# A change to a kernel

A Trainium2 kernel in raw Bass. Each change is traced through the code before it is run; then its result is given, and at the end why.

## The inputs

From the reference program:

~~~python
kernel_name = 'mk_seq_postln_d4_jaxref_r8_ac17f0'
~~~

The reference program's inputs, by name, type and shape:

~~~text
L0_attn_x: float32 [8, 256, 128]
L0_attn_ig_w: float32 [8, 16, 16]
L0_attn_ig_b: float32 [8, 16]
L0_attn_ag_w: float32 [8, 16, 16]
L0_attn_ag_b: float32 [8, 16]
L0_attn_a_param: float32 [128]
L0_ffn_wqkv: float32 [2, 128, 1536]
L0_ffn_q_scale: float32 [2, 64]
L0_ffn_k_scale: float32 [2, 64]
L0_ffn_wo: float32 [2, 512, 128]
L0_ffn_ln_g: float32 [2, 128]
L0_ffn_ln_b: float32 [2, 128]
L0_ffn_w1: float32 [2, 128, 682]
L0_ffn_b1: float32 [2, 682]
L0_ffn_w2: float32 [2, 341, 128]
L0_ffn_b2: float32 [2, 128]
L1_attn_W_in: float32 [128, 512]
L1_attn_conv_w: float32 [256, 1, 4]
L1_attn_conv_b: float32 [256]
L1_attn_W_xproj: float32 [256, 33]
L1_attn_w_dt: float32 [256]
L1_attn_b_dt: float32 [256]
L1_attn_A_log: float32 [256, 16]
L1_attn_D_param: float32 [256]
L1_attn_W_out: float32 [256, 128]
L1_ffn_w_router: float32 [128, 32]
L1_ffn_w_gate: float32 [32, 128, 128]
L1_ffn_w_up: float32 [32, 128, 128]
L1_ffn_w_down: float32 [32, 128, 128]
L2_attn_la_wqs: float32 [16, 128, 64]
L2_attn_la_wks: float32 [16, 128, 64]
L2_attn_la_wvs: float32 [16, 128, 64]
L2_attn_la_pw: float32 [1024, 128]
L2_attn_la_pb: float32 [128]
L2_attn_la_g: float32 [128]
L2_attn_la_b: float32 [128]
L2_attn_lf_w1: float32 [128, 512]
L2_attn_lf_b1: float32 [512]
L2_attn_lf_w2: float32 [512, 128]
L2_attn_lf_b2: float32 [128]
L2_attn_lf_g: float32 [128]
L2_attn_lf_b: float32 [128]
L2_attn_sa_wqs: float32 [16, 128, 64]
L2_attn_sa_wks: float32 [16, 128, 64]
L2_attn_sa_wvs: float32 [16, 128, 64]
L2_attn_sa_pw: float32 [1024, 128]
L2_attn_sa_pb: float32 [128]
L2_attn_sa_g: float32 [128]
L2_attn_sa_b: float32 [128]
L2_attn_pf_w1: float32 [128, 512]
L2_attn_pf_b1: float32 [512]
L2_attn_pf_w2: float32 [512, 128]
L2_attn_pf_b2: float32 [128]
L2_attn_pf_g: float32 [128]
L2_attn_pf_b: float32 [128]
L2_ffn_router_w: float32 [8, 128]
L2_ffn_rg: float32 [8, 128, 512]
L2_ffn_ru: float32 [8, 128, 512]
L2_ffn_rd: float32 [8, 512, 128]
L2_ffn_sg: float32 [128, 1024]
L2_ffn_su: float32 [128, 1024]
L2_ffn_sd: float32 [1024, 128]
L3_attn_w_qkv: float32 [128, 384]
L3_attn_w_o: float32 [128, 128]
L3_attn_log_xi: float32 [16]
L3_ffn_weight: float32 [128, 128]
L3_ffn_alpha: float32 [1]
L3_ffn_bias: float32 [128]
~~~

## The kernel

This version passes the check below. Parts that the changes do not touch are left out, as marked.

~~~python
from collections import namedtuple
from contextlib import ExitStack
import numpy as np
import concourse.bass as bass
from concourse import mybir
F32 = mybir.dt.float32
I32 = mybir.dt.int32
BF16 = mybir.dt.bfloat16
ALU = mybir.AluOpType
ACT = mybir.ActivationFunctionType
AX = mybir.AxisListType
P = 128
B, L, D = 8, 256, 128
T = B * L
NT = T // P
# ... lines 16 to 19 left out
WIN, LH, LDH = 64, 8, 64
# ... lines 21 to 25 left out
DIN, NS, NCONV = 2 * D, 16, 4
# ... lines 27 to 31 left out
AH, ADK, NL, DI = 16, 64, 32, 512
RH, RDH = 16, 8
# ... lines 34 to 36 left out
    def __init__(self, sem, per, past=0):
        self.sem, self.per, self.past = sem, per, past
    def at(self, i, c):
        return i * self.per + (self.past + c + 1)
# ... lines 41 to 48 left out
    sem = lambda name: net.for_good.enter_context(nc.semaphore(name))
    net.for_good = ExitStack()
    net.pools = ([sem(f"other_signal_{k}") for k in range(OTHER_SIGNALS)], net.pool)
    net.stage = 0
def open_stage(nc, net, spec):
    names = [word.split(":") for word in spec.split()]
    pool = net.pools[net.stage % 2]
    if net.stage == 0:
        engines = (nc.sync, nc.scalar, nc.vector, nc.gpsimd)
        for k in range(len(names)):
            engines[k % len(engines)].sem_inc(pool[k], 1)
        nc.all_engine_barrier()
    net.stage += 1
    return group(**{name: Signal(sem, int(per)) for sem, (name, per) in zip(pool, names, strict=False)})
# ... lines 63 to 66 left out
    for sem in pool:
        sp.sem_inc(sem, 1)
def tables():
    f = np.float32
    out = {"ident": np.eye(P, dtype=f), "ones": np.ones((P, P), f)}
    half = np.arange(0, LDH, 2).astype(f)
# ... lines 73 to 101 left out
    at, off = {}, 0
    for n, a in tables().items():
        at[n] = (off, a.shape[1])
# ... lines 105 to 107 left out
def norm_dve(dve, s, n, i, y, turned=True):
# ... lines 109 to 114 left out
        last = dve.bn_stats(n.st[:, t, :], y[:, t, :])
# ... lines 116 to 120 left out
        last = dve.bn_aggr(n.mv[:, t, :], n.st[:, t, :])
    last.then_inc(s.agg.sem, 1)
def norm_apply(dve, s, n, i, y, turned=True):
# ... lines 124 to 129 left out
        last = dve.tensor_scalar(n.xn[:, t, :], y[:, t, :], n.mv[:, t, 0:1], n.rstd[:, t:t + 1],
                                 ALU.subtract, ALU.mult)
# ... lines 132 to 148 left out
        last = pe.transpose(psT[:, t * P:(t + 1) * P], n.xn[:, t, :], n.ident)
# ... lines 150 to 154 left out
def norm_buffers(ctx, nc, net, keep=False, in_psum=True):
# ... lines 156 to 169 left out
def stage_recurrence(nc, net, io):
    net.locals, net.gated = [], []
    net.zero_ready = 16 * (SLOTS // 512)
    net.padded = nc.dram_tensor("padded", [SLOTS + 2 * T, ROW], F32, kind="Internal").ap()
    net.by_token = nc.dram_tensor("by_token", [2 * T + SLOTS, D], F32, kind="Internal").ap()
    G, W2 = 4, 2 * L
    with ExitStack() as ctx:
# ... lines 177 to 189 left out
        bank, ident = net.bank, net.tab("ident")
        cols = lambda g: slice(g * W2, (g + 1) * W2)
        seq = lambda b: slice(b * L, (b + 1) * L)
        tok = lambda g, t: slice(g * W2 + t * P, g * W2 + (t + 1) * P)
        TPG = W2 // P
        H, W = io["L0_attn_ig_w"].shape[0:2]
# ... lines 196 to 420 left out
HPG = 4
# ... lines 422 to 427 left out
def local_rooms(sb, sb16):
    CH, HB = INNER // P, LH // 2
    return group(hT=sb("hT", [P, 2, L]), qsb=sb("scales", [P, DEPTH, 2, LDH]), rope=sb("rope", [P, DEPTH, TPB, 4, LDH]),
                 sq=sb("squares", [P, 2, INNER]), rc=sb("rot_cos", [P, 2, INNER]), rs=sb("rot_sin", [P, 2, INNER]),
                 rot=sb("rotated", [P, 2, 4, INNER]), ss=sb("sum_sq", [P, 4, LH]), rn=sb("inv_norm", [P, 4, LH]),
                 qT=sb("qT", [P, 2, CH, L]), kT=sb("kT", [P, 2, CH, L]), q16=sb16("q16", [P, CH, L]), k16=sb16("k16", [P, CH, L]),
                 v=sb("v", [P, 2, 3, LH, LDH + 1]), top=sb("top", [P, TPB, 2, CH]), top16=sb16("top16", [P, TPB, 2, CH]),
                 top_parts=sb("top_parts", [P, TPB, 2, LDH]), top_row=sb16("minus_top", [P, L]), pick=sb16("pick", [P, CH]),
                 prob=sb("prob", [P, 4, 2 * L]), inv=sb("inv", [P, 4, HB]), o=sb("o", [P, TPB, INNER]), oT=sb("oT", [P, CH, L]))
def local_attention(net, s, r, l, src, dst, x_ready):
    CH, HF, HB = INNER // P, LDH // 2, LH // 2
    VW = LDH + 1
    hT, rope, sq, rc, rs, rot, ss, rn = r.hT, r.rope[:, l], r.sq, r.rc, r.rs, r.rot, r.ss, r.rn
    qT, kT, q16, k16, v, top, top16 = r.qT, r.kT, r.q16, r.k16, r.v, r.top, r.top16
    top_parts, top_row, pick, prob, inv, o, oT = r.top_parts, r.top_row, r.pick, r.prob, r.inv, r.o, r.oT
    bank, ident = [b[:, :] for b in net.bank], net.tab("ident")
    X, M, S, O = bank[0:2], bank[2:4], bank[4:6], bank[6:8]
    tab4 = net.tab("rope").rearrange("p (t c d) -> p t c d", t=TPB, c=4)
    heads = lambda ap: ap.rearrange("p (h d) -> p h d", d=LDH)
    over_heads = lambda ap: ap.unsqueeze(1).to_broadcast([P, LH, ap.shape[1]])
    row = lambda y: slice(LDH * y, LDH * (y + 1))
# ... lines 449 to 454 stand in the diff
        eng.tensor_tensor(rope[:, :, 2 * j, :], tab4[:, :, 2 * j, :], qb(scale), ALU.mult)
        eng.tensor_tensor(rope[:, :, 2 * j + 1, 0:HF], tab4[:, :, 2 * j + 1, 0:HF], qb(scale[:, HF:LDH]), ALU.mult)
        eng.tensor_tensor(rope[:, :, 2 * j + 1, HF:LDH], tab4[:, :, 2 * j + 1, HF:LDH], qb(scale[:, 0:HF]), ALU.mult).then_inc(s.tables.sem, 1)
# ... lines 458 to 465 left out
    def on_sync(sp):
        def middle(i, p):
            sp.wait_ge(s.v_ready.sem, s.v_ready.at(i, TPB))
            sp.dma_start(v[0:WIN, p, 2, :, :], v[WIN:P, p, 0, :, :]).then_inc(s.v_mid.sem, 16)
            sp.dma_start(v[WIN:P, p, 2, :, :], v[0:WIN, p, 1, :, :]).then_inc(s.v_mid.sem, 16)
# ... lines 471 to 473 left out
    def clear(pool):
# ... lines 475 to 477 left out
        pool.tensor_copy(pick[:, :], net.tab("pick2")).then_inc(s.clear.sem, 1)
# ... lines 479 to 483 left out
    def finish_early(pool, q):
        i, m = divmod(q, 4)
        pool.wait_ge(s.turned.sem, s.turned.at(i - 2, m + 1))
# ... lines 487 to 494 left out
        of = heads(rot[:, i, m, :])
        pool.tensor_tensor(of, of, rn[:, m, :].unsqueeze(2).to_broadcast([P, LH, LDH]), ALU.mult).then_inc(s.roped.sem, 1)
    def on_gpsimd(pool):
        def rotate(i, p, t, follows=True):
            if follows:
                pool.wait_ge(s.turned.sem, s.turned.at(i - 2, 2 * t + 2))
# ... lines 501 to 510 left out
            for m in (2 * t, 2 * t + 1):
                pool.wait_ge(s.added.sem, s.added.at(i, m + 1))
                of = heads(rot[:, p, m, :])
                pool.tensor_tensor(of, of, rn[:, m, :].unsqueeze(2).to_broadcast([P, LH, LDH]), ALU.mult).then_inc(s.roped.sem, 1)
# ... lines 515 to 519 left out
        if l == 0:
            for m in range(4):
                first_norms(m)
                if m == 1:
                    for k in range(2):
# ... lines 525 to 527 left out
                        pool.tensor_tensor(of, of, rn[:, k, :].unsqueeze(2).to_broadcast([P, LH, LDH]), ALU.mult).then_inc(s.roped.sem, 1)
# ... lines 529 to 540 left out
    def on_tensor(pe, mlp):
        w = net.wqkv[l]
        def project(i, p, m, to=None):
# ... lines 544 to 547 left out
        def values(i, p, t, to=X):
            pe.wait_ge(s.qkT.sem, s.qkT.at(i, t + 3))
            pe.matmul(to[t], hT[:, p, tok(t)], w[:, 2 * INNER:3 * INNER], start=True, stop=True).then_inc(s.v_ps.sem, 1)
        def turn(i, p, m, to=X):
            pe.wait_ge(s.roped.sem, s.roped.at(i, m + 1))
            for c in range(CH):
                last = pe.transpose(to[m % 2][:, tok(c)], rot[:, p, m, tok(c)], ident)
            last.then_inc(s.turned.sem, 1)
        def highest(i, t):
# ... lines 557 to 571 stand in the diff
                last = pe.transpose(M[0][:, tok(t)], top_parts[:, t, :, :].rearrange("p y w -> p (y w)"), ident)
            last.then_inc(s.top_ps.sem, 1)
        def shifted(i, p, r):
            if r == 0:
                pe.wait_ge(s.top_row.sem, s.top_row.at(i, 1))
            for y in range(2):
                pe.wait_ge(s.exped.sem, s.exped.at(i, r * (y + 1)))
                pe.matmul(S[y], net.ident16[:, :], net.lmask16[:, 0:L].unsqueeze(1).to_broadcast([P, 2, L]), start=True, stop=False)
            for e in range(2):
                c = 2 * r + e
                for y in range(2):
                    pe.matmul(S[y][:, e * L:(e + 1) * L], pick[row(y), c:c + 1].to_broadcast([LDH, P]), top_row[row(y), :], start=False, stop=False)
            for e in range(2):
                c = 2 * r + e
                for keys, queries in WINDOWS:
                    for y in range(2):
                        done = e == 1 and queries.stop == L
                        last = pe.matmul(S[y][:, e * L + queries.start:e * L + queries.stop], kT[row(y), p, c, keys], qT[row(y), p, c, queries],
# ... lines 590 to 620 left out
        def first_half(i, p):
            for j in range(2):
                pe.wait_ge(s.v_ready.sem, s.v_ready.at(i - 2, j + 1))
                project(i, p, j)
        def run(i, p, ahead, behind, mlp=None):
            shifted(i, p, 0)
            if mlp:
                pe.wait_ge(s.v_ready.sem, s.v_ready.at(B - 1, TPB))
# ... lines 629 to 634 left out
            if ahead:
                for j in range(2):
                    if ahead >= 2:
                        pe.wait_ge(s.sind.sem, s.sind.at(i + 2, j + 1))
                    else:
                        pe.wait_ge(s.v_ready.sem, s.v_ready.at(i, j + 1))
# ... lines 641 to 671 left out
        if l == 0:
# ... lines 673 to 694 left out
            pe.wait_ge(s.v_ready.sem, s.v_ready.at(0, 2))
        else:
# ... lines 697 to 711 left out
            pe.wait_ge(s.v_ready.sem, s.v_ready.at(0, 2))
# ... lines 713 to 725 left out
    def square(act, i, m, of=X):
# ... lines 727 to 734 left out
    def on_scalar(act, mlp):
        def copy_qk16(i, m, of=X):
            act.wait_ge(s.turned.sem, s.turned.at(i, m + 1))
            to = k16 if m % 2 else q16
            act.activation(to[:, :, tok(m // 2)], of[m % 2].rearrange("p (c t) -> p c t", t=P), ACT.Copy).then_inc(s.qk16.sem, 1)
        def copy_qkT(i, p, m, of=X):
# ... lines 741 to 745 left out
        def copy_v(i, p, t, of=X):
            act.wait_ge(s.v_ps.sem, s.v_ps.at(i, t + 1))
            act.activation(v[:, p, t, :, 0:LDH], heads(of[t]), ACT.Copy).then_inc(s.v_ready.sem, 1)
# ... lines 749 to 757 left out
        def top_row_act(i):
            act.wait_ge(s.top_ps.sem, s.top_ps.at(i, 1))
            act.activation(top_row[:, :], M[0][:, 0:L], ACT.Copy, scale=-1.0).then_inc(s.top_row.sem, 1)
        def run(i, p, ahead, behind, mlp=None):
# ... lines 762 to 789 left out
        if l == 0:
            act.wait_ge(s.clear.sem, s.clear.at(0, 1))
# ... lines 792 to 837 left out
        of = heads(bank_of[j])
# ... lines 839 to 848 left out
    def on_vector(dve, mlp):
        def highest(i, t):
            for y in range(2):
                dve.wait_ge(s.scored.sem, s.scored.at(i, 2 * t + y + 1))
                dve.tensor_reduce(top[:, t, y, :], M[y].rearrange("p (c k) -> p c k", c=CH), AX.X, ALU.max).then_inc(s.maxed.sem, 1)
# ... lines 854 to 860 left out
        def normalise(i, r):
            of = [O[t][:, 0:HB * VW].rearrange("p (h d) -> p h d", d=VW) for t in range(TPB)]
            for t in range(TPB):
# ... lines 864 to 868 left out
                half = o[:, t, r * HB * LDH:(r + 1) * HB * LDH]
# ... lines 870 to 874 left out
        def run(i, p, ahead, behind, mlp=None):
# ... lines 876 to 899 left out
        def scale(m):
# ... lines 901 to 904 left out
            dve.tensor_tensor(of, of, rn[:, m, :].unsqueeze(2).to_broadcast([P, LH, LDH]), ALU.mult).then_inc(s.roped.sem, 1)
# ... lines 906 to 941 left out
    return group(clear=clear, tables=tables, finish_early=finish_early, early_projection=early_projection, early_shift=early_shift, early_square=early_square,
                 early_rotation=early_rotation, on_sync=on_sync, on_gpsimd=on_gpsimd, on_tensor=on_tensor, on_scalar=on_scalar, on_vector=on_vector,
                 written=written)
# ... lines 945 to 966 left out
def gated_mlp(net, s, r, l, x, final, x_ready):
    C = len(HCH)
    hT, hn, xn, z, both, zn, gate, u, own, end = r.hT, r.hn, r.xn, r.z, r.both, r.zn, r.gate, r.u, r.own, r.end
# ... lines 970 to 974 left out
    tok = lambda t: slice(t * P, (t + 1) * P)
    tiles = lambda b: range(TPB * b, TPB * (b + 1))
    TURNS = range(-3, B + (4 if final else 1))
    real = lambda b: 0 <= b < B
    def clear(pool):
# ... lines 980 to 1085 left out
    def vector_turn(dve):
# ... lines 1087 to 1107 left out
        def add(b):
# ... lines 1109 to 1112 left out
            dst, old = (z[:, :], both[:, b % 2, :]) if final else (x[:, cols(b)], x[:, cols(b)])
# ... lines 1114 to 1141 left out
    return group(clear=clear, gpsimd_turn=gpsimd_turn, tensor_turn=tensor_turn, scalar_turn=scalar_turn, vector_turn=vector_turn,
                 written=written, banks_free=banks_free, TURNS=TURNS)
def first_layer(nc, net, io):
    with ExitStack() as ctx:
        sb = lambda name, shape: ctx.enter_context(nc.sbuf_tensor(net.name(name), shape, F32))
        sb16 = lambda name, shape: ctx.enter_context(nc.sbuf_tensor(net.name(name), shape, BF16))
# ... lines 1148 to 1248 left out
def stage_scan(nc, net, io, xc, sz):
    with ExitStack() as ctx:
# ... lines 1251 to 1255 left out
        CH, PAD = 4, NCONV - 1
# ... lines 1257 to 1272 left out
        bank, ident = net.bank, net.tab("ident")
        flat = lambda ap: ap.rearrange("p c t -> p (c t)")
        both = lambda ap: ap.unsqueeze(1).to_broadcast([P, 2, L])
# ... lines 1276 to 1290 left out
        tok = lambda t: slice(t * P, (t + 1) * P)
        tiles = lambda i: range(TPB * i, TPB * (i + 1))
        with nc.Block() as block:
# ... lines 1294 to 1463 left out
            def _(act):
# ... lines 1465 to 1521 left out
                def decay(n):
# ... lines 1523 to 1562 left out
            def _(dve):
# ... lines 1564 to 1578 left out
                def columns(k, of, bank_of):
                    dve.wait_ge(s.cc_ps.sem, s.cc_ps.at(0, k + 1))
                    wide = (of.stop - of.start) * NS
# ... lines 1582 to 1666 left out
def choose(dve, link, scores, iota, best, eq, index, hot, n):
    wide = lambda ap: ap.unsqueeze(2).to_broadcast([P, NT, n])
# ... lines 1669 to 1682 left out
def stage_switch_experts(nc, net, io):
    net.attentions, net.mlps = [], []
    with ExitStack() as ctx:
# ... lines 1686 to 1689 left out
        before, ones = (sb(k, [P, P], BF16) for k in ("before", "ones16"))
# ... lines 1691 to 1707 left out
        bank = net.bank
        logits = net.w_in[:, 0:NT * E1].rearrange("p (t e) -> p t e", e=E1)
        wide = lambda ap: ap.unsqueeze(2).to_broadcast([P, NT, E1])
# ... lines 1711 to 1721 left out
        turned = lambda m, j, c: y_flat[:, kept_at(m, j) + c * P:kept_at(m, j) + (c + 1) * P]
# ... lines 1723 to 1731 left out
        with nc.Block() as block:
            def fold(pe, m):
                row = lambda h: slice(ADK * (h % 2), ADK * (h % 2) + ADK)
# ... lines 1735 to 1742 left out
                for n in range(6, GROUPS):
# ... lines 1744 to 1749 left out
                    else:
                        half, odd = ((n - 6) % 2, (n - 6) // 2) if n < 10 else ((n - 11) // 2, (n - 11) % 2)
# ... lines 1752 to 1759 left out
            def copy_fold(act, m):
                for n in range(GROUPS):
# ... lines 1762 to 1767 left out
                    else:
                        half, odd = ((n - 6) % 2, (n - 6) // 2) if n < 10 else ((n - 11) // 2, (n - 11) % 2)
# ... lines 1770 to 1858 left out
            def _(dve):
                count = [0]
# ... lines 1861 to 1982 left out
    bank, ident = net.bank, net.tab("ident")
# ... lines 1984 to 1987 left out
        at = 5 * (k + 1) if first and k < 2 else 6 * k + 3 if k < K else 6 * (K - 1) + 4 + k - K
# ... lines 1989 to 2159 left out
    bank, ident = net.bank, net.tab("ident")
# ... lines 2161 to 2165 left out
    tok = lambda t: slice(t * P, (t + 1) * P)
    tiles = lambda b: range(TPB * b, TPB * (b + 1))
# ... lines 2168 to 2332 left out
def second_layer(nc, net, first, between, second, end):
    (w_la, mask_la, src_la, dst_la, load), (w_sa, mask_sa, src_sa, dst_sa, _) = first, second
    with ExitStack() as ctx:
        sb = lambda name, shape: ctx.enter_context(nc.sbuf_tensor(net.name(name), shape, F32))
        K, C = ATT_K, DI // P
        rooms = group(U=sb("U", [P, 2, AH, P]), Z=sb("Z", [P, AH, P]), xs=sb("xs", [P, K, P]), x_tok=sb("x_rows", [P, 2, D]),
                      S=sb("prob", [P, AH, NL]), A=sb("probT", [P, 2, AH * NL]), top=sb("top", [P, AH]), tot=sb("total", [P, AH]), inv=sb("inv", [P, AH]),
# ... lines 2340 to 2351 left out
        bank = net.bank
# ... lines 2353 to 2358 left out
        nothing = lambda eng: None
# ... lines 2360 to 2410 left out
def stage_mha(nc, net, w, mask, src, dst, load=()):
# ... lines 2412 to 2417 left out
def stage_top2_experts(nc, net, io):
    with ExitStack() as ctx:
# ... lines 2420 to 2425 left out
        before, ones = (sb(k, [P, P], BF16) for k in ("before", "ones16"))
# ... lines 2427 to 2437 left out
        both = with_id[:, :, :, :].rearrange("p k t w -> p (k t w)")[:, 0:2 * NT * D].rearrange("p (k t d) -> p k t d", k=2, t=NT)
# ... lines 2439 to 2452 left out
        bank = net.bank
        logits = logits_of(net).rearrange("p (t e) -> p t e", e=E2)
        wide = lambda ap: ap.unsqueeze(2).to_broadcast([P, NT, E2])
# ... lines 2456 to 2459 left out
        with nc.Block() as block:
# ... lines 2461 to 2471 left out
            def _(pe):
                pe.wait_ge(net.ld_w3, net.w3_ready)
                def count():
# ... lines 2475 to 2543 left out
            def _(act):
                def number_rows():
                    for half in range(2):
                        for c in range(2):
                            of = net.x_tok[:, half * T // 2:(half + 1) * T // 2].rearrange("p (t d) -> p t d", d=D)
                            act.activation(with_id[:, c, half * NT // 2:(half + 1) * NT // 2, 0:D], of, ACT.Copy).then_inc(s.with_id.sem, 1)
# ... lines 2550 to 2599 left out
            def _(dve):
                count = [0]
                def link(ins):
                    count[0] += 1
                    ins.then_inc(s.v.sem, 1)
                    dve.wait_ge(s.v.sem, s.v.at(0, count[0]))
# ... lines 2606 to 2722 left out
            def _(sp):
# ... lines 2724 to 2727 left out
                for half in stored:
                    sp.wait_ge(half, 16 * PER * E2 // 4)
# ... lines 2730 to 2738 left out
def decayed_attention_and_ternary(nc, net, io, out):
    with ExitStack() as ctx:
        sb = lambda name, shape: ctx.enter_context(nc.sbuf_tensor(net.name(name), shape, F32))
        sb16 = lambda name, shape: ctx.enter_context(nc.sbuf_tensor(net.name(name), shape, BF16))
        n = norm_buffers(ctx, nc, net)
        W, CH, HR = 32, RH // HPG, RDH // 2
        SPAN = L + P
        xi, rate = sb("xi", [P, RH]), sb("rate", [P, RH // 2])
        qk = sb("qk_wide", [P, TPB, 2, RH, W])
        prod = sb("prod", [P, 4, 8, 2, HR])
        q16, k16 = (sb16(k, [P, CH, L]) for k in ("q16", "k16"))
        v = sb("v", [P, 2, TPB, RH, W])
        free = net.moe_w[2][:, :, :].rearrange("p e f -> p (e f)").rearrange("p (k c t) -> p k c t", k=4, c=CH)
        qT, kT = [free[:, k] for k in (0, 1)], [free[:, k] for k in (2, 3)]
        top, top16 = sb("top", [P, TPB, HPG, CH]), sb16("top16", [P, TPB, HPG, CH])
        top_parts, top_row = sb("top_parts", [P, TPB, HPG, W]), sb16("minus_top", [P, SPAN])
        pick = sb16("pick", [P, CH])
        prob = sb("prob", [P, CH, HPG, SPAN])
        wide, inv = sb("out_wide", [P, CH, L]), sb("inv", [P, TPB, RH])
        o, oT = sb("o", [P, TPB, D]), sb("oT", [P, L])
        FEW = 3
        s = open_stage(nc, net, "clear:2 rate0:1 rate:1 decay:1 proj:2 v_ready:2 products:2 wide:2 turned:4 qk_first:2 qk_second:2 "
                       "cast:4 scored:12 maxed:12 top16:1 top_parts:1 top_ps:1 top_row:1 shifted:16 exped:16 causal:4 mixed:2 o_wide:2 o_ps:2 "
                       "row_inv:2 o_ready:2 oT_ps:1 oT_ready:1 " + NORM +
                       f" mag:1 mean_ps:1 limits:3 tern:1 wT_ps:1 wT:1 t_ps:{B} t_sum:{B} t_stats:{B} t_agg:{B} t_var:{B} t_rstd:{B} t_out:{FEW} t_last:{B - FEW}")
        above, below, mag, wT = (sb(k, [P, P]) for k in ("above", "below", "magnitude", "ternaryT"))
        abs_sum, delta, mdelta = sb("abs_sum", [P, 1]), sb("delta", [P, 1]), sb("minus_delta", [P, 1])
        t_st, t_mv, t_ve, t_rstd = sb("t_st", [P, NT, 6]), sb("t_mv", [P, NT, 2]), sb("t_ve", [P, NT]), sb("t_rstd", [P, NT])
        w, alpha, bias = ternary_inputs(net)
        bank, ident = [b[:, :] for b in net.bank], net.tab("ident")
        S, M, X = bank[0:4], bank[4:6], bank[6:8]
        y_bank, xnT_bank = X[0][:, 0:L], X[0][:, L:2 * L]
        first_tops = M + S
        top_bank = lambda i, u: M[u % 2] if i else first_tops[u % len(first_tops)]
        row = lambda y: slice(W * y, W * (y + 1))
        tok = lambda t: slice(t * P, (t + 1) * P)
# ... lines 2775 to 2780 stand in the diff
        TURN = [("k", 0), ("q", 0), ("k", 1), ("q", 1)]
        turn_bank = lambda m: X[1 - m % 2]
        copied = lambda i, m: (s.qk_first if m < 2 else s.qk_second).at(i, m % 2 + 1)
        copies = lambda m: (s.qk_first if m < 2 else s.qk_second).sem
        def runs(run):
            for i in range(B):
                run(i, i % 2, min(2, B - 1 - i), i > 0)
        with nc.Block() as block:
            @block.sync
            def _(sp):
                sp.dma_start(xi[:, :], io["L3_attn_log_xi"].partition_broadcast(P)).then_inc(net.ld_xi, 16)
                sp.dma_start(w, io["L3_ffn_weight"]).then_inc(net.ld_t, 16)
                sp.dma_start(alpha, io["L3_ffn_alpha"].partition_broadcast(P)).then_inc(net.ld_t, 16)
                sp.dma_start(bias, io["L3_ffn_bias"].partition_broadcast(P)).then_inc(net.ld_t, 16)
                each = B // 4
                for k in range(4):
# ... lines 2797 to 2803 left out
            def _(pool):
                def causal(i, c):
                    pool.wait_ge(s.exped.sem, s.exped.at(i, HPG * (c + 1)))
                    for at in (0, L):
                        of = prob[:, c, :, at:at + P]
                        last = pool.affine_select(of, of, [[0, HPG], [1, P]], ALU.is_ge, pool.to_reg(0.0), base=0, channel_multiplier=-1)
                    last.then_inc(s.causal.sem, 1)
                def cast(i, p, first=0):
                    pool.wait_ge(s.scored.sem, s.scored.at(i, 0))
# ... lines 2813 to 2826 left out
                pool.memset(qk[:, :, :, :, :], 0.0).then_inc(s.clear.sem, 1)
# ... lines 2828 to 2830 left out
                pool.tensor_copy(pick[:, :], net.tab("pick4")).then_inc(s.clear.sem, 1)
# ... lines 2832 to 2864 left out
            def _(pe):
                pe.wait_ge(net.ld_w3, net.w3_ready)
                def project(i, t):
                    pe.matmul(X[t][:, 0:3 * D], net.xT[:, i * L + t * P:i * L + (t + 1) * P], net.w_qkv3[:, :], start=True, stop=True).then_inc(s.proj.sem, 1)
                def taken(i):
                    pe.wait_ge(s.v_ready.sem, s.v_ready.at(i, TPB))
                    pe.wait_ge(s.products.sem, s.products.at(i, TPB))
                def turn(i, m):
                    which, t = TURN[m]
                    pe.wait_ge(s.wide.sem, s.wide.at(i, TPB))
                    if m >= 2:
                        pe.wait_ge(copies(m - 2), copied(i, m - 2))
                    for c in range(CH):
                        last = pe.transpose(turn_bank(m)[:, tok(c)], qk[:, t, "qk".index(which), HPG * c:HPG * (c + 1), :].rearrange("p h w -> p (h w)"), ident)
                    last.then_inc(s.turned.sem, 1)
                def free_top(i, u):
                    if i == 0:
                        if u >= len(first_tops):
                            pe.wait_ge(s.maxed.sem, s.maxed.at(0, u - len(first_tops) + 1))
                    elif u >= 2:
                        pe.wait_ge(s.maxed.sem, s.maxed.at(i, u - 1))
                    else:
# ... lines 2887 to 2909 stand in the diff
                def turn_top(i):
                    pe.wait_ge(s.top_parts.sem, s.top_parts.at(i, 1))
                    for k, t in enumerate((0, 1, 1)):
                        last = pe.transpose(M[0][:, tok(k)], top_parts[:, t, :, :].rearrange("p y w -> p (y w)"), ident)
                    last.then_inc(s.top_ps.sem, 1)
                def shifted(i, p, c):
                    if c == 0:
                        pe.wait_ge(s.top_row.sem, s.top_row.at(i, 1))
                    for y in range(HPG):
                        pe.wait_ge(s.exped.sem, s.exped.at(i, HPG * (c - 1) + y + 1 if c else 0))
                        pe.matmul(S[y][:, 0:SPAN], pick[row(y), c:c + 1].to_broadcast([W, P]), top_row[row(y), :], start=True, stop=False)
                    for y in range(HPG):
                        pe.matmul(S[y][:, 0:L], kT[p][row(y), c, 0:P], qT[p][row(y), c, :], start=False, stop=False)
                    for y in range(HPG):
                        pe.matmul(S[y][:, L:SPAN], kT[p][row(y), c, P:L], qT[p][row(y), c, P:L], start=False, stop=True)\
                            .then_inc(s.shifted.sem, 1)
                def mix(i, p, half):
                    pe.wait_ge(s.causal.sem, s.causal.at(i, 2 * (half + 1)))
# ... lines 2928 to 2951 left out
                def mean():
                    pe.wait_ge(s.mag.sem, s.mag.at(0, 1))
                    pe.wait_ge(s.maxed.sem, s.maxed.at(B - 1, 12))
                    pe.matmul(M[1][:, 0:1], net.tab("ones"), abs_sum[:, :], start=True, stop=True).then_inc(s.mean_ps.sem, 1)
                def turn_weights():
                    pe.wait_ge(s.tern.sem, s.tern.at(0, 1))
                    pe.transpose(M[1][:, P:2 * P], above[:, :], ident).then_inc(s.wT_ps.sem, 1)
# ... lines 2959 to 2969 left out
                def run(i, p, ahead, behind):
                    if not ahead:
                        mean()
                    turn_top(i)
                    shifted(i, p, 0)
# ... lines 2975 to 2988 stand in the diff
                    if not ahead:
                        ternary(0)
                        ternary(1)
                    if ahead:
                        turn(i + 1, 0)
                        if behind:
                            pe.wait_ge(s.oT_ready.sem, s.oT_ready.at(i - 1, 1))
                        turn(i + 1, 1)
# ... lines 2997 to 3002 stand in the diff
                        ternary(3)
# ... lines 3004 to 3011 stand in the diff
                        score_top(i + 1, 4, 5)
                        mask_top(i + 1, 4, 5)
                    else:
                        ternary(4)
                    shifted(i, p, 3)
                    if ahead:
                        score_top(i + 1, 6, 7)
                    if ahead:
                        mask_top(i + 1, 6, 7)
# ... lines 3021 to 3025 left out
                    if ahead:
                        score_top(i + 1, 8, 9)
                        mask_top(i + 1, 8, 9)
                    pe.wait_ge(s.o_wide.sem, s.o_wide.at(i, 1))
                    mix(i, p, 1)
                    if ahead:
                        score_top(i + 1, 10, 11)
                        mask_top(i + 1, 10, 11)
# ... lines 3034 to 3041 left out
                for t in ORDER:
                    project(0, t)
# ... lines 3044 to 3053 stand in the diff
                for t in ORDER:
                    project(1, t)
# ... lines 3056 to 3064 left out
            def _(act):
                act.wait_ge(net.ld_xi, 16)
                act.activation(xi[:, :], xi[:, :], ACT.Exp, scale=-1.0).then_inc(s.rate0.sem, 1)
                act.wait_ge(s.clear.sem, s.clear.at(0, 2))
                def take(i, p, t):
                    act.wait_ge(s.turned.sem, s.turned.at(i, 0))
                    act.wait_ge(s.proj.sem, s.proj.at(i, ORDER.index(t) + 1))
# ... lines 3072 to 3075 left out
                    act.activation(v[:, p, t, :, 0:RDH], X[t][:, 2 * D:3 * D].rearrange("p (h d) -> p h d", d=RDH), ACT.Copy)\
                        .then_inc(s.v_ready.sem, 1)
                def copy_qk(i, p, m):
                    which, t = TURN[m]
                    act.wait_ge(s.turned.sem, s.turned.at(i, m + 1))
                    to = kT[p] if which == "k" else qT[p]
                    act.activation(to[:, :, tok(t)], turn_bank(m).rearrange("p (c t) -> p c t", t=P), ACT.Copy).then_inc(s.qk_second.sem, 1)
                def top_row_act(i):
                    act.wait_ge(s.top_ps.sem, s.top_ps.at(i, 1))
                    act.activation(top_row[:, :], M[0][:, 0:SPAN], ACT.Copy, scale=-1.0).then_inc(s.top_row.sem, 1)
                def exp(i, c, first=0, end=HPG):
                    for y in range(first, end):
                        act.wait_ge(s.shifted.sem, s.shifted.at(i, HPG * c + y + 1))
                        act.activation(prob[:, c, y, :], S[y][:, 0:SPAN], ACT.Exp, scale=RDH ** -0.5)\
                            .then_inc(s.exped.sem, 1)
                def copy_wide(i, half):
                    act.wait_ge(s.mixed.sem, s.mixed.at(i, half + 1))
                    act.wait_ge(s.o_ps.sem, s.o_ps.at(i, 0))
                    act.activation(wide[:, 2 * half:2 * half + 2, :], X[1].rearrange("p (c t) -> p c t", c=2), ACT.Copy).then_inc(s.o_wide.sem, 1)
# ... lines 3095 to 3131 left out
            def _(dve):
                dve.wait_ge(s.rate0.sem, s.rate0.at(0, 1))
                dve.tensor_scalar(rate[:, :], xi[:, 1:RH:2], RDH ** 0.5, None, ALU.mult).then_inc(s.rate.sem, 1)
                dve.wait_ge(s.rate.sem, s.rate.at(0, 1))
                dve.wait_ge(s.clear.sem, s.clear.at(0, 1))
# ... lines 3137 to 3142 left out
                last.then_inc(s.decay.sem, 1)
                dve.wait_ge(s.decay.sem, s.decay.at(0, 1))
                y_tok = y_bank.rearrange("p (t d) -> p t d", d=D)
                def rotate(i):
                    dve.wait_ge(s.turned.sem, s.turned.at(i, 0))
                    for k, t in enumerate(ORDER):
                        dve.wait_ge(s.v_ready.sem, s.v_ready.at(i, k + 1))
                        dve.wait_ge(s.wide.sem, s.wide.at(i, k))
# ... lines 3151 to 3156 left out
                        dve.tensor_tensor(prod[:, 3, :, :, :], od, cos, ALU.mult).then_inc(s.products.sem, 1)
                        dve.wait_ge(s.products.sem, s.products.at(i, k + 1))
                        dst = qk[:, t, :, :, 0:RDH].rearrange("p j h (e x) -> p (j h) e x", x=2).rearrange("p (g y) e x -> p g y e x", y=HPG)
                        dve.tensor_tensor(dst[:, :, 2:4, :, 0], prod[:, 0, :, :, :], prod[:, 1, :, :, :], ALU.subtract)
                        dve.tensor_tensor(dst[:, :, 2:4, :, 1], prod[:, 2, :, :, :], prod[:, 3, :, :, :], ALU.add).then_inc(s.wide.sem, 1)
                def copy_first(i, p):
                    for m in range(2):
                        which, t = TURN[m]
                        dve.wait_ge(s.turned.sem, s.turned.at(i, m + 1))
                        to = kT[p] if which == "k" else qT[p]
                        dve.tensor_copy(to[:, :, tok(t)], turn_bank(m).rearrange("p (c t) -> p c t", t=P)).then_inc(s.qk_first.sem, 1)
                def highest(i, u):
                    dve.wait_ge(s.scored.sem, s.scored.at(i, u + 1))
                    if u < HPG:
                        to, count = top[:, 0, u, :], CH
                    else:
                        y, half = (u - HPG) % HPG, (u - HPG) // HPG
                        to, count = top[:, 1, y, 2 * half:2 * half + 2], 2
                    dve.tensor_reduce(to, top_bank(i, u).rearrange("p (c k) -> p c k", c=count), AX.X, ALU.max).then_inc(s.maxed.sem, 1)
# ... lines 3176 to 3182 left out
                def normalise(i):
# ... lines 3184 to 3188 left out
                    for t in range(TPB):
                        dve.wait_ge(s.row_inv.sem, s.row_inv.at(i, t + 1))
                        dve.tensor_tensor(o[:, t, :].rearrange("p (h d) -> p h d", d=RDH), of[t][:, :, 0:RDH],
                                          inv[:, t, :].unsqueeze(2).to_broadcast([P, RH, RDH]), ALU.mult).then_inc(s.o_ready.sem, 1)
                def weights():
# ... lines 3194 to 3196 left out
                    dve.tensor_scalar(mdelta[:, :], M[1][:, 0:1], 1.0 / (D * D), -0.7, ALU.mult, ALU.mult).then_inc(s.limits.sem, 1)
# ... lines 3198 to 3205 left out
                    dve.tensor_tensor(wT[:, :], M[1][:, P:2 * P], ident, ALU.add).then_inc(s.wT.sem, 1)
# ... lines 3207 to 3270 left out
def network(nc, io, out):
    at, width = table_layout()
    with ExitStack() as ctx:
        sb = lambda name, shape: ctx.enter_context(nc.sbuf_tensor(name, shape, F32))
        net = Shared()
        net.count = 0
# ... lines 3277 to 3279 left out
        net.name = name
        net.tabs = sb("tabs", [P, width])
        net.tab = lambda n: net.tabs[:, at[n][0]:at[n][0] + at[n][1]]
        net.xT, net.x_tok = sb("xT", [P, T]), sb("x_tok", [P, T])
        net.neghalf, net.eps = sb("neghalf", [P, 64]), sb("eps", [P, 64])
        net.ident16, net.lmask16, net.cmask16 = (ctx.enter_context(nc.sbuf_tensor(k, [P, w], BF16)) for k, w in (
            ("ident16", P), ("lmask16", L + P), ("cmask16", L + P)))
        net.pick16 = ctx.enter_context(nc.sbuf_tensor("pick16", [P, PART], BF16))
        net.bank = [ctx.enter_context(nc.psum_tensor(f"bank{k}", [P, 512], F32)) for k in range(8)]
        sem = lambda name: ctx.enter_context(nc.semaphore(name))
        net.ld_x, net.ld_w, net.ld_moe, net.ld_a, net.out_done = (sem(n) for n in ("ld_x", "ld_w", "ld_moe", "ld_a", "out_done"))
        net.pool = [sem(f"stage_signal_{k}") for k in range(60)]
        net.loads_sp, net.loads_moe = [], []
        net.ld_s, net.ld_s_count = sem("ld_s"), 0
        net.xw = sb("x_work", [P, T])
# ... lines 3295 to 3304 left out
        net.small = lambda key, l: small[key, l][:, :]
        net.w_in, net.w_out, net.w_xproj = sb("w_in", [P, 2 * DIN]), sb("w_out", [P, 2, D]), sb("w_xproj", [P, 2, XP])
        net.conv_w, net.conv_b, net.w_dt = sb("conv_w", [P, 2, NCONV]), sb("conv_b", [P, 2]), sb("w_dt", [1, DIN])
        net.b_dt, net.a_log, net.d_par = sb("b_dt", [P, 2]), sb("a_log", [P, 2, NS]), sb("d_par", [P, 2])
# ... lines 3309 to 3315 left out
        net.w_router = sb("w_router", [P, E1])
        net.loads_sp.append((net.w_router[:, :], io["L1_ffn_w_router"]))
        net.moe_w = [sb(f"moe_w{k}", [P, E1, P]) for k in range(3)]
        net.loads_moe = [(net.moe_w[k][:, :, :], io[nm].rearrange("e h f -> h e f"))
                         for k, nm in enumerate(("L1_ffn_w_gate", "L1_ffn_w_up", "L1_ffn_w_down"))]
        net.moved, net.stored, net.fetched, net.rows_in, net.zeroed = (sem(k) for k in ("moved", "stored", "fetched", "rows_in", "zeroed"))
        net.slots = [nc.dram_tensor(f"slots{k}", [SLOTS + (k + 1) * T, D], F32, kind="Internal").ap() for k in range(2)]
# ... lines 3323 to 3372 left out
def second_weights(nc, net, io, scope):
    sb = lambda name, shape: scope.enter_context(nc.sbuf_tensor(name, shape, F32))
    col = lambda ap: ap.rearrange("(c p) -> p c", p=P)
    row = lambda ap: ap.rearrange("(o d) -> o d", o=1)
# ... lines 3377 to 3433 left out
~~~

## The check

Each version is built for the chip and then run in the instruction-level simulator with its race detector on. The run must end, and the outputs must be finite and agree with the reference within bounds. A version can fail by a data race, a semaphore race, a deadlock, NaN or inf, wrong values, a read of memory that it has not written, or a refusal by the build. The simulator fills memory that was never written with NaN and refuses most reads of bytes that still belong to an earlier tile. The race detector takes semaphore waits and drains, with what follows from them, as order. Queue order serves between TensorE's matmuls and transposes, except in the row-tile case below; on another engine it does not order a compute instruction's write after an earlier compute instruction's read, whatever the distance. It also counts as data races, when nothing orders them, two engines on one PSUM bank and 32-partition quadrant, reads included; two matmuls from different row tiles of one tiling mode into one bank and quadrant; and two Pool instructions in which different Q7 cores both read or both write the same 16 partitions, the cores being counted from each operand's start partition. A wait on an engine's compute instruction covers its earlier compute instructions. Most reads of SBUF or PSUM bytes last written under another tensor's name are refused, padding included.

## Change 1, to the kernel above

~~~diff
--- before.py
+++ after.py
@@ -449,6 +449,7 @@
     tok = lambda t: slice(t * P, (t + 1) * P)
     WINDOWS = ((slice(0, P), slice(0, P)), (slice(WIN, WIN + P), slice(P, P + WIN)), (slice(P, L), slice(P + WIN, L)))
     mask_of = lambda t: net.lmask16[:, tok(t)]
+    BLOCKS = [(slice(a, a + WIN), slice(b, b + WIN)) for a, b in ((0, 0), (WIN, WIN), (WIN, 0), (0, WIN))]
     def table(eng, j):
         qb = lambda x: x.unsqueeze(1).to_broadcast([P, TPB, x.shape[1]])
         scale = r.qsb[:, l, j, :]
@@ -557,15 +558,17 @@
             pe.wait_ge(s.qk16.sem, s.qk16.at(i, 2 * t + 2))
             if t == 1:
                 pe.wait_ge(s.maxed.sem, s.maxed.at(i, 2))
-            for y in range(2):
-                pe.matmul(M[y], mask_of(t), net.ident16[:, :].unsqueeze(1).to_broadcast([P, CH, P]), start=True, stop=False)
             for c in range(CH):
                 for keys, queries in WINDOWS[t:2 * t + 1]:
                     at = slice(queries.start - t * P, queries.stop - t * P)
                     for y in range(2):
-                        last = pe.matmul(M[y][at, tok(c)], q16[row(y), c, queries], k16[row(y), c, keys], start=False, stop=(c == CH - 1))
-                        if c == CH - 1 and queries.stop == (t + 1) * P:
-                            last.then_inc(s.scored.sem, 1)
+                        pe.matmul(M[y][at, tok(c)], q16[row(y), c, queries], k16[row(y), c, keys], start=(c == 0), stop=False)
+            for y in range(2):
+                by_chunk = M[y].rearrange("p (c k) -> p c k", c=CH)
+                for keys, queries in BLOCKS:
+                    last = pe.matmul(by_chunk[queries, :, keys], mask_of(t)[keys, queries],
+                                     net.ident16[keys, keys].unsqueeze(1).to_broadcast([WIN, CH, WIN]), start=False, stop=True)
+                last.then_inc(s.scored.sem, 1)
         def turn_top(i):
             pe.wait_ge(s.top_parts.sem, s.top_parts.at(i, 1))
             for t in range(TPB):
@@ -2775,6 +2778,7 @@
         tiles = lambda k: net.tab(k).rearrange("p (t k) -> p t k", t=TPB)
         rcos, rsin = tiles("rcos"), tiles("rsin")
         diagonal = net.cmask16[:, 0:P]
+        low, high = slice(0, WIN), slice(WIN, P)
         t_bank = lambda k: M[(k + 1) % 2][:, 0:L]
         tern_tiles = lambda k: range(TPB * k, TPB * (k + 1))
         ORDER = (1, 0)
@@ -2887,23 +2891,22 @@
                         pe.wait_ge(s.top_row.sem, s.top_row.at(i, 0))
                 def mask_top(i, *us):
                     for u in us:
-                        old = u < HPG
-                        if old:
-                            free_top(i, u)
-                        to = top_bank(i, u).rearrange("p (c k) -> p c k", c=CH if old else 2)[:, :, 0:P] if old else top_bank(i, u).rearrange("p (c k) -> p c k", c=2)[:, :, P:L]
-                        last = pe.matmul(to, diagonal, net.ident16[:, :].unsqueeze(1).to_broadcast([P, to.shape[1], P]), start=old, stop=not old)
-                        if not old:
-                            last.then_inc(s.scored.sem, 1)
+                        count = CH if u < HPG else 2
+                        by_chunk = top_bank(i, u).rearrange("p (c k) -> p c k", c=count)
+                        by_chunk = by_chunk if u < HPG else by_chunk[:, :, P:L]
+                        for keys, queries in ((low, low), (high, high), (high, low)):
+                            last = pe.matmul(by_chunk[queries, :, keys], diagonal[keys, queries],
+                                             net.ident16[keys, keys].unsqueeze(1).to_broadcast([WIN, count, WIN]), start=False, stop=True)
+                        last.then_inc(s.scored.sem, 1)
                 def score_top(i, *us):
                     for u in us:
                         to = top_bank(i, u)
                         pe.wait_ge(s.cast.sem, s.cast.at(i, 2 if u < HPG else 4))
+                        free_top(i, u)
                         if u < HPG:
                             for c in range(CH):
-                                last = pe.matmul(to[:, tok(c)], q16[row(u), c, 0:P], k16[row(u), c, 0:P], start=False, stop=(c == CH - 1))
-                            last.then_inc(s.scored.sem, 1)
+                                pe.matmul(to[:, tok(c)], q16[row(u), c, 0:P], k16[row(u), c, 0:P], start=(c == 0), stop=False)
                         else:
-                            free_top(i, u)
                             y, half = (u - HPG) % HPG, (u - HPG) // HPG
                             for e in range(2):
                                 pe.matmul(to[:, e * L:(e + 1) * L], q16[row(y), 2 * half + e, P:L], k16[row(y), 2 * half + e, :], start=(e == 0), stop=False)
@@ -2975,14 +2978,11 @@
                     if not ahead:
                         turn_weights()
                     if ahead:
-                        mask_top(i + 1, 0)
                         taken(i + 1)
                     if behind:
                         if not ahead:
                             pe.wait_ge(s.x_updated.sem, s.x_updated.at(i - 1, 0))
                         by_token(i - 1)
-                    if ahead:
-                        mask_top(i + 1, 1)
                     shifted(i, p, 1)
                     if behind:
                         turn_output(i - 1)
@@ -2997,6 +2997,7 @@
                     shifted(i, p, 2)
                     if ahead:
                         score_top(i + 1, 0, 1)
+                        mask_top(i + 1, 0, 1)
                     else:
                         ternary(2)
                     if not ahead:
@@ -3004,8 +3005,8 @@
                     if ahead:
                         turn(i + 1, 2)
                         turn(i + 1, 3)
+                        score_top(i + 1, 2, 3)
                         mask_top(i + 1, 2, 3)
-                        score_top(i + 1, 2, 3)
                         pe.wait_ge(copies(2), copied(i + 1, 2))
                     mix(i, p, 0)
                     if ahead:
@@ -3044,10 +3045,7 @@
                 taken(0)
                 for m in range(4):
                     turn(0, m)
-                for u in range(0, HPG, 2):
-                    mask_top(0, u, u + 1)
-                    score_top(0, u, u + 1)
-                for u in range(HPG, 12, 2):
+                for u in range(0, 12, 2):
                     score_top(0, u, u + 1)
                     mask_top(0, u, u + 1)
                 pe.wait_ge(copies(3), copied(0, 3))
~~~

### Trace

1. Hunks in the diff's order.
- `BLOCKS`: four 64×64 (keys, queries) pairs, (0,0), (64,64), (64,0), (0,64).
- `highest` of `local_attention`: the opening mask matmul into `M[y]` (banks 2, 3) goes; the score matmuls take `start=(c == 0)`; four block-mask matmuls per `y` follow and carry `s.scored`.
- `low, high`: slices 0:64 and 64:128.
- `mask_top`: three block matmuls with `start=False`, the last incrementing `s.scored`; `score_top` calls `free_top` for every `u` and uses `start=(c == 0)` for `u < HPG`.
- `run`: the early `mask_top(i + 1, 0)` and `mask_top(i + 1, 1)` go; masks follow the scores for `u` = 0 to 3.
- Prologue: one loop over `range(0, 12, 2)`, scores before masks.

2. Shapes. `LH * LDH` = 512 and `project` writes `INNER` columns of `w` into one bank, so `INNER` is taken as 512 and `CH` = 4; `TPB` = L/P = 2. `by_chunk` is [128, 4, 128]. A block has the stationary `mask_of(t)[keys, queries]` of [64, 64], the moving `ident16[keys, keys]` broadcast to [64, 4, 64], and the output `by_chunk[queries, :, keys]` of [64, 4, 64]. Both SBUF operands start at `keys.start`, the output at `queries.start`, each 0 or 64. The Trainium skill, "TensorE: Matmul & The Clock Gate", puts the row position at the operands' start partition and the column position at the output's, at 0, 32, 64 or 96. All four blocks satisfy this; operands are bf16 in SBUF, output fp32 within one bank.

3. Values of the local mask. The old matmul gave out[q, c, k] = sum over j of mask[j, q] · ident[j, k] = mask[k, q]. A block gives mask[k, q] for k in `keys`, q in `queries`, and the four blocks cover all 128×128. `lmask16` and `ident16` are read under the same names and ranges as before, so nothing unwritten enters.

4. Written bits in `highest`. At t = 0, `WINDOWS[0:1]` is one window, `at` = 0:128. For c = 0 `start=True` clears bank `M[y]` on all four quadrants; c = 1 to 3 overwrite columns 128:512; the masks then add. At t = 1, `WINDOWS[1:3]` gives `at` = 0:64 (queries 128:192) and `at` = 64:128 (queries 192:256). Both start at c = 0. Does the second start clear the first? The Trainium skill, "PSUM — Partial Sum Buffer", says a start clears the bank only on the quadrants the matmul writes: quadrants 0, 1 for the first and 2, 3 for the second. They are disjoint, so the sums are score plus mask in both halves.

5. Semaphore `s.scored` in the local stage. Before: one increment per `y`, at c = 3 and the window ending at (t+1)·128, two per `t`. After: one per `y` on the last block, two per `t`. The DVE waits `s.scored.at(i, 2 * t + y + 1)`, values 1, 2, 3, 4 within a trip, in the order y = 0, y = 1. MATMULs complete in program order, so each increment covers its bank's scores. The count is unchanged. The waits on `s.qk16` and `s.maxed` still stand ahead of the first write into `M`.

6. Neighbours of the new block matmuls on TensorE. For `y` = 0, bank 2, the writes in order are:
- block 1, keys 0:64, queries 0:64: row tile 0, quadrants 0, 1, columns c·128+0:64;
- block 2, keys 64:128, queries 64:128: row tile 64, quadrants 2, 3;
- block 3, keys 64:128, queries 0:64: row tile 64, quadrants 0, 1, columns c·128+64:128;
- block 4, keys 0:64, queries 64:128: row tile 0, quadrants 2, 3.
All four are K = 64, M = 64, one tiling mode. Block 1 and block 3 write bank 2, quadrants 0 and 1, from row tiles 0 and 64. Block 2 and block 4 write quadrants 2 and 3 from row tiles 64 and 0. Does anything order them? The loop `for keys, queries in BLOCKS:` holds only `pe.matmul`; the single `last.then_inc(s.scored.sem, 1)` comes after the fourth block, and TensorE has no `wait_ge` inside. One matmul stands between the members of each pair, but it is no wait or drain. The check gives queue order no force across row tiles and counts two such matmuls into one bank and quadrant as a data race; the PSUM page adds that disjoint columns of a bank and quadrant still collide. This holds for the first call, t = 0, y = 0.

7. Scores against masks at t = 1. The scores into `M[y]` use `q16[row(y), ...]` with K = 64 and 64 queries, row tile 64·y, also a 64×64 mode. For y = 0 the last score into quadrants 2, 3 of bank 2 is from row tile 0, and block 2 follows from row tile 64 into the same quadrants with no wait. In the old code the mask was one K = 128 matmul and each bank took scores from a single row tile `row(y)`, so this second conflict is new as well.

8. The decayed stage, `mask_top`. (low, low) is row tile 0 into quadrants 0, 1; (high, high) is row tile 64 into quadrants 2, 3; (high, low) is row tile 64 into quadrants 0, 1. The first and third share bank `top_bank(i, u)` and quadrants 0, 1 from different row tiles, with no wait in the loop: the same conflict, first at u = 0 in bank 4. The omitted block (keys low, queries high) is harmless only if `cmask16` is zero there; the table's lines are left out.

9. Flags and waits of the decayed stage. For u < 4, `start=(c == 0)` clears the bank on 128 partitions, the four chunks fill 512 columns, and the mask adds. `s.scored` takes one increment per `u` in the order 0 to 11, twelve a trip as `scored:12` states. `free_top(i, u)` now precedes the first score: for i = 0, u = 6 waits `maxed.at(0, 1)` for bank `first_tops[0]`; for i = 3, u = 2 waits `maxed.at(3, 1)` for `M[0]`; for u < 2 the printed wait is `top_row.at(i, 0)`. The removed early `mask_top` calls carried only `free_top`, which is now met later at `score_top(i + 1, 0, 1)`; a later wait on the previous trip's `top_row` makes no cycle. Part of `free_top` is left out.

10. Weighing. Shapes, flags and counts close in steps 2 to 5 and 9, so the build should accept the kernel and no hang is expected. The row-tile conflict of step 6 does not depend on the schedule and arises in the first layer's first `highest`, ahead of those in steps 7 and 8. The forecast is a data race on a PSUM bank and quadrant, between blocks 1 and 3 in bank 2.

Verdict before the run: it fails with a data race (chance of passing: 6 in 100).

### Result

The version failed with a data race.

~~~text
PsumBankConflict: PSUM bank conflict (core 0): PE WRITE(bank2) and the earlier PE WRITE(bank2) both use PSUM bank 2, partitions 0-31, and nothing orders them: the earlier instruction is PE instruction #97 and engine PE is only synchronized with PE instructions through #87. PSUM collision: two Tensor Engine matmuls from different row tiles (stationary operands at SBUF partitions 0 and 64, tiling mode 64x64) write the same PSUM bank quadrant (partitions 0-63 and 0-63) without ordering. The PE array runs different row tiles of one tiling mode concurrently; on trn2 this is NRT error 1004 (PSUM_COLLISION) at 4 or more fp32 columns per matmul and silently wrong sums at 1-2 columns.
Prior Instruction I-1258 :  PE Matmult out=[dt.float32@bank2_set:[[512, 64], [128, 4], [1, 64]]] in=[dt.bfloat16@ident16_set:[[128, 64], [0, 4], [1, 64]], dt.bfloat16@lmask16_set:[[384, 64], [1, 64]]] start_tensor_calc=False stop_tensor_calc=True tile_size=(64, 64) tile_position=(0, 0) 
Current Instruction I-1260 :  PE Matmult out=[dt.float32@bank2_set+64:[[512, 64], [128, 4], [1, 64]]] in=[dt.bfloat16@ident16_set+8256:[[128, 64], [0, 4], [1, 64]], dt.bfloat16@lmask16_set+24576:[[384, 64], [1, 64]]] start_tensor_calc=False stop_tensor_calc=True tile_size=(64, 64) tile_position=(64, 0) 
~~~

## Trying a fix

Step 6 found it: I-1258 is block 1 at tile_position (0, 0), I-1260 block 3 at (64, 0), both on bank2, partitions 0-63. Steps 7 and 8 name the siblings. Contracting all 128 rows gives every mask block row tile 0.

~~~diff
--- before.py
+++ after.py
@@ -567,6 +567,6 @@
                 by_chunk = M[y].rearrange("p (c k) -> p c k", c=CH)
                 for keys, queries in BLOCKS:
-                    last = pe.matmul(by_chunk[queries, :, keys], mask_of(t)[keys, queries],
-                                     net.ident16[keys, keys].unsqueeze(1).to_broadcast([WIN, CH, WIN]), start=False, stop=True)
+                    last = pe.matmul(by_chunk[queries, :, keys], mask_of(t)[:, queries],
+                                     net.ident16[:, keys].unsqueeze(1).to_broadcast([P, CH, WIN]), start=False, stop=True)
                 last.then_inc(s.scored.sem, 1)
         def turn_top(i):
@@ -2896,6 +2896,6 @@
                         by_chunk = by_chunk if u < HPG else by_chunk[:, :, P:L]
                         for keys, queries in ((low, low), (high, high), (high, low)):
-                            last = pe.matmul(by_chunk[queries, :, keys], diagonal[keys, queries],
-                                             net.ident16[keys, keys].unsqueeze(1).to_broadcast([WIN, count, WIN]), start=False, stop=True)
+                            last = pe.matmul(by_chunk[queries, :, keys], diagonal[:, queries],
+                                             net.ident16[:, keys].unsqueeze(1).to_broadcast([P, count, WIN]), start=False, stop=True)
                         last.then_inc(s.scored.sem, 1)
                 def score_top(i, *us):
~~~

Each block still yields mask[k, q], since the identity columns select the same keys. All blocks now share row tile 0 in a 128x64 mode, while the scores use 64x64, 64x128 or 32x128, so no pair of one mode differs in row tile without a wait. Counts and written bits stay. The remaining risks are the acceptance of the 128x64 mode and the omitted block of `cmask16`, which is likely zero. A pass is expected. Chance of passing: 85 in 100.

The patched version stopped with an error in the simulator.

~~~text
RuntimeError: I-1260: start=False matmul into bank2 outside an open accumulation group in that PSUM bank (none started, already stopped, or the data belongs to another group): missing start=True?
~~~

### A second try, on top of the first

The run got past the first message: no row-tile conflict is reported, but the first patch left another fault that it had hidden. The instruction count is unchanged, so I-1260 is still block 3 of `BLOCKS`, keys 64:128 and queries 0:64. At t = 0, y = 0 the score with c = 0 opens the group in bank2. Block 1 then writes partitions 0-63 with `stop=True` and closes it there. Block 2 passes, since partitions 64-127 are still open. Block 3 returns to partitions 0-63 with `start=False` and finds the group stopped. Block 4 would meet the same after block 2. In `mask_top`, (high, low) follows (low, low) in the same way. The stop belongs on the last block of each query half only; a new start would clear the written bits and lose sums.

~~~diff
--- before.py
+++ after.py
@@ -568,5 +568,5 @@
                 for keys, queries in BLOCKS:
                     last = pe.matmul(by_chunk[queries, :, keys], mask_of(t)[:, queries],
-                                     net.ident16[:, keys].unsqueeze(1).to_broadcast([P, CH, WIN]), start=False, stop=True)
+                                     net.ident16[:, keys].unsqueeze(1).to_broadcast([P, CH, WIN]), start=False, stop=(keys != queries))
                 last.then_inc(s.scored.sem, 1)
         def turn_top(i):
@@ -2897,5 +2897,5 @@
                         for keys, queries in ((low, low), (high, high), (high, low)):
                             last = pe.matmul(by_chunk[queries, :, keys], diagonal[:, queries],
-                                             net.ident16[:, keys].unsqueeze(1).to_broadcast([P, count, WIN]), start=False, stop=True)
+                                             net.ident16[:, keys].unsqueeze(1).to_broadcast([P, count, WIN]), start=False, stop=(keys == high))
                         last.then_inc(s.scored.sem, 1)
                 def score_top(i, *us):
~~~

In `highest` blocks 1 and 2 stay open and blocks 3 and 4 close one query half each. In `mask_top` (low, low) stays open, (high, high) closes the upper half and (high, low) the lower. Every half is closed once, before `s.scored` rises. Signal counts are unchanged. The remaining risks are the two starts of one bank at t = 1, on separate quadrants, and the decayed stage, which no run has yet shown. Chance of passing: 84 in 100.

The patched version passed the check.

The last run confirms both patches together; no run tested a `mask_top` hunk alone, and the patched version was not run on a chip. The first patch cures the row-tile conflict and adds no wait. The second changes only stop flags: it satisfies the simulator and changes nothing that a chip observes. It gives up the 64-row contraction: each block contracts 128 rows, half of them zeros of `ident16`. Scores first and masks in blocks remain. That the omitted `cmask16` block is "likely zero" was a guess at left-out table lines.

## Why change 1 failed

The deciding rule stands in the first message: matmuls from different row tiles of one tiling mode may not write one bank quadrant unordered. The Trainium skill, "PSUM — Partial Sum Buffer", agrees and reports error 1004 on trn2 from 4 fp32 columns per matmul. Each block of `highest` writes 4·64 = 256, and each block of `mask_top` 256 or 2·64 = 128, so a chip would be harmed too.

Before the change, the local mask was a single matmul per bank over all 128 rows, and the smaller tiles that `highest` wrote into `M[y]` all came from `row(y)`.

The second fault has its own rule: in the simulator these `start=False` matmuls must each fall in a group still open on its bank and partitions, so here only the last block of each query half may carry the stop. The same page says that `last_mm` has no observable effect on hardware: this rule is the simulator's, not a hazard of the chip.

The trace in hindsight. Step 6 decided it: it listed the four blocks with row tile and quadrants and named the pair of the first message. The last sentence of step 9 is false: `free_top` is printed whole, its last line being the wait on `s.top_row` that opens the `mask_top` hunk.

Step 10's "Shapes, flags and counts close" is false for the flags. Steps 4 and 9 followed the starts and the written bits but not `stop=True`, which every block carried; the second message shows it.

Step 2 cites `project`, whose body is left out; the printed matmul that writes `INNER` columns of `w` into one bank is the one in `values`. The first message settles step 2's inference that `CH` = 4: the output pattern holds `[128, 4]`.

No run reported the conflicts of steps 7 and 8; the patched version has neither. Step 8's doubt about the omitted block of `cmask16` rests on left-out table lines: the patched version still omits the block and its outputs agree, which supports the omission but does not show the table. Step 10's claim that the first layer's first `highest` comes first rested on left-out call order; the message confirms the stage and the bank.

To carry over. When one K = 128 matmul is split into smaller tiles, list each tile's operand start partition and its output bank and quadrants. Two tiles of one tiling mode with different operand starts that write one bank and quadrant need a semaphore wait or a drain between them, even at disjoint columns, unless they are moved apart; one such cure is to give them one row tile, another is to give them different tiling modes or banks. List the stop flags as well: in the simulator, for matmuls issued as these are, only the last tile into a group's partitions may close it.
